# Deeper one-hot buffering: four buffer pairs and a three-chunk lead for the Vector engine in the embedding-bag counting pipeline

A Trainium2 kernel in raw Bass, reviewed for correctness before it was run.

## The reference

~~~python
import numpy as np
import jax
import jax.numpy as jnp
def _softmax(x, axis=-1):
    return jax.nn.softmax(x, axis=axis)
def _gelu(x):
    return jax.nn.gelu(x, approximate=True)
def _silu(x):
    return jax.nn.silu(x)
def _sigmoid(x):
    return jax.nn.sigmoid(x)
def _layernorm(x, axis=-1, eps=1e-05):
    m = jnp.mean(x, axis=axis, keepdims=True)
    v = jnp.var(x, axis=axis, keepdims=True)
    return (x - m) / jnp.sqrt(v + eps)
def _scatter_add(tgt, idx, src, axis=0):
    return tgt.at[idx].add(src)
def _segment_sum(src, seg, n):
    return jax.ops.segment_sum(src, seg, n)
kernel_name = 'mk_rec_standalone_d1_rec_r8_f362c4'
def setup_inputs(seed: int=0):
    np.random.seed(seed)
    _w = jnp.asarray
    def _rec_inputs():
        import jax
        import jax.numpy as jnp
        _rk = jax.random.key(seed)
        r_dense_features = -0.000520686 + 1.00062 * jax.random.normal(jax.random.fold_in(_rk, 1), (512, 512), jnp.float32)
        r_sparse_features = jax.random.randint(jax.random.fold_in(_rk, 2), (26, 512, 50), 0, 12500, jnp.int32)
        return (r_dense_features, r_sparse_features)
    r_dense_features, r_sparse_features = _rec_inputs()
    def _L0_rec_setup():
        import jax, jax.numpy as jnp
        import numpy as np
        NUM_TABLES = 26
        NUM_EMB = 12500
        EMB_DIM = 64
        DENSE_DIM = 512
        BATCH = 512
        BAG = 50
        HIDDEN_OUT = 512
        def _mlp(x, w1, b1, w2, b2):
            h = jax.nn.relu(x @ w1.T + b1)
            return jax.nn.relu(h @ w2.T + b2)
        key = jax.random.key(seed)
        ks = jax.random.split(key, 12)
        dense_features = jax.random.normal(ks[0], (BATCH, DENSE_DIM), dtype=jnp.float32)
        sparse_features = jax.random.randint(ks[1], (NUM_TABLES, BATCH, BAG), 0, NUM_EMB, dtype=jnp.int64)
        emb_tables = jax.random.normal(ks[2], (NUM_TABLES, NUM_EMB, EMB_DIM), dtype=jnp.float32) * 0.01
        d_w1 = jax.random.normal(ks[3], (DENSE_DIM, DENSE_DIM), dtype=jnp.float32) * (1.0 / np.sqrt(DENSE_DIM))
        d_b1 = jnp.zeros((DENSE_DIM,), dtype=jnp.float32)
        d_w2 = jax.random.normal(ks[4], (EMB_DIM, DENSE_DIM), dtype=jnp.float32) * (1.0 / np.sqrt(DENSE_DIM))
        d_b2 = jnp.zeros((EMB_DIM,), dtype=jnp.float32)
        feat_dim = EMB_DIM * NUM_TABLES + EMB_DIM
        o_w1 = jax.random.normal(ks[5], (HIDDEN_OUT, feat_dim), dtype=jnp.float32) * (1.0 / np.sqrt(feat_dim))
        o_b1 = jnp.zeros((HIDDEN_OUT,), dtype=jnp.float32)
        o_w2 = jax.random.normal(ks[6], (1, HIDDEN_OUT), dtype=jnp.float32) * (1.0 / np.sqrt(HIDDEN_OUT))
        o_b2 = jnp.zeros((1,), dtype=jnp.float32)
        return dict(dense_features=dense_features, sparse_features=sparse_features, emb_tables=emb_tables, d_w1=d_w1, d_b1=d_b1, d_w2=d_w2, d_b2=d_b2, o_w1=o_w1, o_b1=o_b1, o_w2=o_w2, o_b2=o_b2)
    _L0_rec_all = _L0_rec_setup()
    _L0_rec_in = {k: v for k, v in _L0_rec_all.items() if k in ('emb_tables', 'd_w1', 'd_b1', 'd_w2', 'd_b2', 'o_w1', 'o_b1', 'o_w2', 'o_b2')}
    del _L0_rec_all
    return {'r_dense_features': r_dense_features, 'r_sparse_features': r_sparse_features, 'L0_rec_emb_tables': _L0_rec_in['emb_tables'], 'L0_rec_d_w1': _L0_rec_in['d_w1'], 'L0_rec_d_b1': _L0_rec_in['d_b1'], 'L0_rec_d_w2': _L0_rec_in['d_w2'], 'L0_rec_d_b2': _L0_rec_in['d_b2'], 'L0_rec_o_w1': _L0_rec_in['o_w1'], 'L0_rec_o_b1': _L0_rec_in['o_b1'], 'L0_rec_o_w2': _L0_rec_in['o_w2'], 'L0_rec_o_b2': _L0_rec_in['o_b2']}
def reference(r_dense_features, r_sparse_features, L0_rec_emb_tables, L0_rec_d_w1, L0_rec_d_b1, L0_rec_d_w2, L0_rec_d_b2, L0_rec_o_w1, L0_rec_o_b1, L0_rec_o_w2, L0_rec_o_b2):
    import jax
    import jax.numpy as jnp
    def _L0_rec_ref(dense_features, sparse_features, emb_tables, d_w1, d_b1, d_w2, d_b2, o_w1, o_b1, o_w2, o_b2):
        import jax, jax.numpy as jnp
        import numpy as np
        NUM_TABLES = 26
        NUM_EMB = 12500
        EMB_DIM = 64
        DENSE_DIM = 512
        BATCH = 512
        BAG = 50
        HIDDEN_OUT = 512
        def _mlp(x, w1, b1, w2, b2):
            h = jax.nn.relu(x @ w1.T + b1)
            return jax.nn.relu(h @ w2.T + b2)
        dense_x = _mlp(dense_features, d_w1, d_b1, d_w2, d_b2)
        pooled = jax.vmap(lambda tbl, idx: jnp.take(tbl, idx, axis=0).sum(axis=1))(emb_tables, sparse_features)
        B = dense_features.shape[0]
        emb_x = jnp.transpose(pooled, (1, 0, 2)).reshape(B, -1)
        features = jnp.concatenate([dense_x, emb_x], axis=1)
        logits = _mlp(features, o_w1, o_b1, o_w2, o_b2)
        return logits
    y = _L0_rec_ref(r_dense_features, r_sparse_features, L0_rec_emb_tables, L0_rec_d_w1, L0_rec_d_b1, L0_rec_d_w2, L0_rec_d_b2, L0_rec_o_w1, L0_rec_o_b1, L0_rec_o_w2, L0_rec_o_b2)
    return y
_drawn_inputs = setup_inputs
def setup_inputs(seed=0):
    import zlib
    import numpy as np
    out = dict(_drawn_inputs(seed))
    spreads = {'L0_rec_d_b1': (0.0, 0.1), 'L0_rec_d_b2': (0.0, 0.1), 'L0_rec_o_b1': (0.0, 0.1)}
    factors = {}
    for name, (base, spread) in spreads.items():
        noise = np.random.default_rng([zlib.crc32(name.encode()), seed]).standard_normal(out[name].shape)
        drawn = base * np.exp(spread * noise) if base else spread * noise
        out[name] = jnp.asarray(drawn.astype(out[name].dtype))
    for name, factor in factors.items():
        out[name] = (out[name] * factor).astype(out[name].dtype)
    return out
~~~

## The kernel before

This version passed the check below.

~~~python
from contextlib import ExitStack
import concourse.bass as bass
from concourse import mybir
def embedding_bag_mlp_program(nc, dense_T, bag_index, tables, d_w1T, d_b1, d_w2T, d_b2,
                              o_w1T, o_b1, o_w2T, o_b2, logits):
    fp32, bf16 = mybir.dt.float32, mybir.dt.bfloat16
    ALU = mybir.AluOpType
    ACT = mybir.ActivationFunctionType
    AX = mybir.AxisListType
    P = 128
    T, V, E = tables.shape
    DD, B = dense_T.shape
    HID = o_w1T.shape[1]
    BAG = 50
    ROWS = -(-V // P)
    LAST = V - (P - 1) * ROWS
    HALF = P // 2
    SLOT = P
    NSLOT = B // SLOT
    PAIRS = SLOT // 2
    GROUP = 512 // ROWS
    CHUNK = 2 * GROUP
    GROUPS = [(q, min(GROUP, PAIRS - q)) for q in range(0, PAIRS, GROUP)]
    CHUNKS = [(q, min(CHUNK, PAIRS - q)) for q in range(0, PAIRS, CHUNK)]
    NC, NG = len(CHUNKS), len(GROUPS)
    AHEAD = 2
    PIECES = 7
    PW = ROWS // PIECES * E
    PIECE_AT = {(1, 1): 0, (1, 4): 1, (2, 0): 2, (2, 3): 3, (2, 5): 4, (3, 1): 5, (3, 4): 6}
    MAGIC = 1.5 * 2.0 ** 23
    KD, KH, KF = DD // P, HID // P, T * E // P
    assert ROWS % PIECES == 0 and T % 2 == 0 and NSLOT % 2 == 0 and NSLOT * NC % 2 == 0
    assert NSLOT * NG % 2 == 0 and BAG <= HALF
    ctx = ExitStack()
    with ctx:
        def sb(name, shape, dt):
            return ctx.enter_context(nc.sbuf_tensor(name, shape, dt))
        def pb(name, shape, dt=fp32):
            return ctx.enter_context(nc.psum_tensor(name, shape, dt))
        def sem(name):
            return ctx.enter_context(nc.semaphore(name))
        tab = [sb(f"table{i}", [P, ROWS * E], fp32) for i in range(2)]
        res = [sb(f"residual{i}", [P, ROWS * E], fp32) for i in range(2)]
        counts = [sb(f"counts{i}", [P, SLOT * ROWS], bf16) for i in range(2)]
        oh_hi = [sb(f"onehot_hi{i}", [P, CHUNK, P], bf16) for i in range(2)]
        oh_lo = [sb(f"onehot_lo{i}", [P, CHUNK, ROWS], bf16) for i in range(2)]
        pooled = sb("pooled", [P, NSLOT * T * E], fp32)
        idx = [sb(f"bag_index{i}", [P, B // 2], fp32) for i in range(2)]
        hi2 = [sb(f"hi_twice{i}", [P, B // 2, 2], bf16) for i in range(2)]
        lo2 = [sb(f"lo_twice{i}", [P, B // 2, 2], bf16) for i in range(2)]
        quot, hi_f = (sb(n, [P, B // 2], fp32) for n in ("quotient", "hi_float"))
        inv_rows = sb("inverse_rows", [P, 1], fp32)
        ramp = sb("ramp", [P, P], bf16)
        ident = sb("ident", [P, P], fp32)
        part_sum = [sb(f"part_sum{i}", [P, E], fp32) for i in range(2)]
        dense_x = sb("dense_x", [E, B], fp32)
        b_d1 = sb("bias_d1", [P, KH], fp32)
        b_d2 = sb("bias_d2", [E, 1], fp32)
        b_o1 = sb("bias_o1", [P, KH], fp32)
        b_o2 = sb("bias_o2", [1, 1], fp32)
        w_o2 = sb("weight_o2", [P, KH], fp32)
        out_row = hi_f[0:1, :], quot[0:1, :]
        parts = [x[:, :].bitcast(bf16) for x in tab]
        parts_h = [x.rearrange("p (w h) -> p w h", h=2) for x in parts]
        res_h = [x[:, :].bitcast(bf16).rearrange("p (w h) -> p w h", h=2) for x in res]
        pooled_s = pooled[:, :].rearrange("p (s f) -> p s f", s=NSLOT)
        xT = res[1][:, 0:KD * B].rearrange("p (k n) -> p k n", k=KD)
        w_d1 = res[1][:, KD * B:KD * (B + HID)].rearrange("p (k n) -> p k n", k=KD)
        w_d2 = res[1][:, KD * (B + HID):KD * (B + HID) + KH * E].rearrange("p (k n) -> p k n", k=KH)
        h_d = pooled[:, 0:KH * B].rearrange("p (k n) -> p k n", k=KH)
        KW = (ROWS * E) // HID
        w_a = tab[0][:, 0:KW * HID].rearrange("p (k n) -> p k n", k=KW)
        w_b = res[0][:, 0:(KF - KW) * HID].rearrange("p (k n) -> p k n", k=KF - KW)
        w_dense = res[0][0:E, (KF - KW) * HID:(KF - KW + 1) * HID]
        h_o = res[1][:, 0:KH * B].rearrange("p (k n) -> p k n", k=KH)
        KC = (KF + 1) // 2
        feat = [counts[k // KC][:, :].bitcast(fp32)[:, (k % KC) * B:(k % KC + 1) * B] for k in range(KF)]
        w_feat = [w_a[:, k, :] if k < KW else w_b[:, k - KW, :] for k in range(KF)]
        ps_cnt = [pb(f"ps_counts{i}", [P, 2, 512]) for i in range(2)]
        ps_acc = [pb(f"ps_pooled{i}", [P, 512]) for i in range(2)]
        ps_mlp = [pb(f"ps_mlp{i}", [P, 512]) for i in range(2)]
        constants = sem("constants")
        tails_zero = sem("tails_zero")
        table_loaded = [sem(f"table_loaded{i}") for i in range(2)]
        index_loaded = [sem(f"index_loaded{i}") for i in range(2)]
        index_split = sem("index_split")
        onehot_ready = sem("onehot_ready")
        group_ready = sem("group_ready")
        counts_ready = sem("counts_ready")
        residual_ready = sem("residual_ready")
        parts_ready = sem("parts_ready")
        slot_done = sem("slot_done")
        reduced = sem("reduced")
        acc_free = sem("acc_free")
        dense_loaded = sem("dense_loaded")
        weights_loaded = sem("weights_loaded")
        mlp_ready = sem("mlp_ready")
        mlp_used = sem("mlp_used")
        feat_ready = sem("feat_ready")
        feat_used = [sem(f"feat_used{i}") for i in range(2)]
        out_stored = sem("out_stored")
        GT, CT = NSLOT * NG, NSLOT * NC
        LOADS = 3 * 16
        LOOPS = T // 2 - 1
        def groups_before(s, c):
            return s * NG + min(2 * c, NG)
        block = ctx.enter_context(nc.Block())
        @block.sync
        def _(sp):
            def load_table(t, i):
                for p0, p1 in ((0, 112), (112, P - 1)):
                    sp.dma_start(tab[i][p0:p1, :],
                                 tables[t, p0 * ROWS:p1 * ROWS, :].rearrange("(p r) e -> p (r e)", r=ROWS)
                                 ).then_inc(table_loaded[i], 16)
                sp.dma_start(tab[i][P - 1:P, 0:LAST * E],
                             tables[t, (P - 1) * ROWS:V, :].rearrange("(p r) e -> p (r e)", p=1)
                             ).then_inc(table_loaded[i], 16)
            sp.wait_ge(tails_zero, 2)
            load_table(0, 0)
            with nc.allow_non_contiguous_dma(reason="bias columns, once"):
                for dst, src in ((xT, dense_T.rearrange("(k p) n -> p k n", p=P)),
                                 (w_d1, d_w1T.rearrange("(k p) n -> p k n", p=P)),
                                 (w_d2, d_w2T.rearrange("(k p) n -> p k n", p=P)),
                                 (b_d1[:, :], d_b1.rearrange("(k p) -> p k", p=P)),
                                 (b_d2[:, :], d_b2.rearrange("(p n) -> p n", n=1)),
                                 (b_o1[:, :], o_b1.rearrange("(k p) -> p k", p=P)),
                                 (b_o2[:, :], o_b2.rearrange("(p n) -> p n", n=1)),
                                 (w_o2[:, :], o_w2T.rearrange("(k p) n -> p (k n)", p=P))):
                    sp.dma_start(dst, src).then_inc(dense_loaded, 16)
            load_table(1, 1)
            with sp.Fori(0, LOOPS) as u:
                sp.wait_ge(slot_done, u * (2 * NSLOT) + NSLOT)
                load_table(u * 2 + 2, 0)
                sp.wait_ge(slot_done, u * (2 * NSLOT) + 2 * NSLOT)
                load_table(u * 2 + 3, 1)
            sp.wait_ge(slot_done, (T - 1) * NSLOT)
            for dst, src in ((w_a, o_w1T[E:E + KW * P, :].rearrange("(k p) n -> p k n", p=P)),
                             (w_b, o_w1T[E + KW * P:, :].rearrange("(k p) n -> p k n", p=P)),
                             (w_dense, o_w1T[0:E, :])):
                sp.dma_start(dst, src).then_inc(weights_loaded, 16)
            sp.wait_ge(mlp_used, 2 * KH + 3)
            for h in range(2):
                sp.dma_start(logits[h * (B // 2):(h + 1) * (B // 2), :].rearrange("b n -> n b"), out_row[h]
                             ).then_inc(out_stored, 16)
            sp.wait_ge(out_stored, 32)
        @block.gpsimd
        def _(pool):
            nc.gpsimd.iota(ramp[:, :], pattern=[[1, P]], base=0, channel_multiplier=0,
                           allow_small_or_imprecise_dtypes=True).then_inc(constants, 1)
            nc.gpsimd.memset(ident[:, :], 0.0).then_inc(constants, 1)
            pool.wait_ge(constants, 2)
            nc.gpsimd.affine_select(out=ident[:, :], in_=ident[:, :], compare_op=ALU.not_equal, fill=1.0,
                                    base=0, pattern=[[-1, P]], channel_multiplier=1).then_inc(constants, 1)
            nc.gpsimd.memset(inv_rows[:, :], 1.0 / ROWS)
            pool.drain()
            def load_index(t, i):
                pool.dma_start(idx[i][:, :], bag_index[t, :, :]).then_inc(index_loaded[i], 16)
            def split_index(t, i, turn, load):
                two = [P, B // 2, 2]
                pool.wait_ge(index_loaded[i], turn * 16 + 16)
                nc.gpsimd.tensor_tensor(quot[:, :], idx[i][:, :], inv_rows[:, :].broadcast_to([P, B // 2]), ALU.mult)
                pool.drain()
                nc.gpsimd.tensor_scalar(hi_f[:, :], quot[:, :], -(ROWS - 1) / (2.0 * ROWS), None, ALU.add)
                pool.drain()
                nc.gpsimd.tensor_scalar(quot[:, :], hi_f[:, :], MAGIC, None, ALU.add)
                pool.drain()
                nc.gpsimd.tensor_scalar(hi_f[:, :], quot[:, :], -MAGIC, None, ALU.add)
                pool.drain()
                nc.gpsimd.tensor_scalar(quot[:, :], hi_f[:, :], -float(ROWS), None, ALU.mult)
                pool.drain()
                if not (isinstance(t, int) and t < 2):
                    pool.wait_ge(onehot_ready, t * CT - CT)
                nc.gpsimd.tensor_tensor(lo2[i][:, :, :], idx[i][:, :].unsqueeze(2).broadcast_to(two),
                                        quot[:, :].unsqueeze(2).broadcast_to(two), ALU.add
                                        ).then_inc(index_split, 1)
                nc.gpsimd.tensor_copy(hi2[i][:, :, :], hi_f[:, :].unsqueeze(2).broadcast_to(two)
                                      ).then_inc(index_split, 1)
                pool.drain()
                if load:
                    load_index(t + 2, i)
            load_index(0, 0)
            load_index(1, 1)
            split_index(0, 0, 0, True)
            split_index(1, 1, 0, True)
            with pool.Fori(1, LOOPS) as u:
                split_index(u * 2, 0, u, True)
                split_index(u * 2 + 1, 1, u, True)
            split_index(T - 2, 0, LOOPS, False)
            split_index(T - 1, 1, LOOPS, False)
        @block.vector
        def _(dve):
            def onehots(t, i, n):
                k, c = divmod(n, NC)
                q0, m = CHUNKS[c]
                if n == 0:
                    dve.wait_ge(index_split, t * 2 + 2)
                if n >= 2 or not isinstance(t, int) or t >= 1:
                    dve.wait_ge(group_ready, t * GT + groups_before(*divmod(n - 1, NC)))
                col = k * PAIRS + q0
                for dst, src, w in ((oh_hi[n % 2], hi2[i], P), (oh_lo[n % 2], lo2[i], ROWS)):
                    shape = [P, m, w // 2, 2]
                    last = nc.vector.tensor_tensor(
                        dst[:, 0:m, :].rearrange("p m (w two) -> p m w two", two=2),
                        src[:, col:col + m, :].unsqueeze(2).broadcast_to(shape),
                        ramp[:, 0:w].rearrange("p (w two) -> p w two", two=2).unsqueeze(1).broadcast_to(shape),
                        ALU.is_equal)
                last.then_inc(onehot_ready, 1)
            def residual(t, i, x, turn):
                if x == 0:
                    dve.wait_ge(table_loaded[i], turn * LOADS + LOADS)
                w = slice(x * PW, (x + 1) * PW)
                nc.vector.tensor_tensor(res[i][:, w], tab[i][:, w], parts_h[i][:, w, 1], ALU.subtract
                                        ).then_inc(residual_ready, 1)
            def last_part(t, i, x):
                w = slice(x * PW, (x + 1) * PW)
                dve.wait_ge(residual_ready, t * PIECES + x + 1)
                nc.vector.tensor_tensor(parts_h[i][:, w, 0], res[i][:, w], res_h[i][:, w, 1], ALU.subtract
                                        ).then_inc(parts_ready, 1)
            def pool_slot(t, k):
                s = t * NSLOT + k
                acc = ps_acc[k % 2]
                dve.wait_ge(slot_done, s + 1)
                nc.vector.tensor_reduce(part_sum[k % 2][:, :], acc[:, 0:2 * E].rearrange("p (e h) -> p e h", h=2),
                                        AX.X, ALU.add).then_inc(reduced, 1)
                dve.wait_ge(reduced, s + 1)
                nc.vector.tensor_tensor(pooled_s[:, k, bass.ds(t * E, E)], part_sum[k % 2][:, :], acc[:, 2 * E:3 * E],
                                        ALU.add).then_inc(acc_free, 1)
            def table(t, i, turn_next, last):
                for k in range(NSLOT):
                    for p in range(NC):
                        n = (k + 1) * NC + AHEAD + p
                        x = None if last else PIECE_AT.get((k, p))
                        if x is not None:
                            residual(t + 1, 1 - i, x, turn_next)
                        if n < CT:
                            onehots(t, i, n)
                        elif not last:
                            onehots(t + 1, 1 - i, n - CT)
                        if x is not None:
                            last_part(t + 1, 1 - i, x)
                    pool_slot(t, k)
            nc.vector.memset(part_sum[0][:, :], 0.0).then_inc(acc_free, 2)
            for i in range(2):
                nc.vector.memset(tab[i][96:P, LAST * E:], 0.0).then_inc(tails_zero, 1)
            dve.wait_ge(constants, 1)
            for n in range(NC + AHEAD):
                onehots(0, 0, n)
                if n >= AHEAD:
                    residual(0, 0, n - AHEAD, 0)
                    last_part(0, 0, n - AHEAD)
            dve.wait_ge(mlp_used, KH + 1)
            with dve.Fori(0, LOOPS) as u:
                table(u * 2, 0, u, False)
                table(u * 2 + 1, 1, u + 1, False)
            table(T - 2, 0, LOOPS, False)
            table(T - 1, 1, None, True)
            for k in range(1, KF, 2):
                dve.wait_ge(feat_ready, k + 1)
                nc.vector.tensor_copy(feat[k], ps_mlp[1][:, :]).then_inc(feat_used[1], 1)
        @block.scalar
        def _(act):
            def copy_counts(t, n):
                k, g = divmod(n, NG)
                q0, m = GROUPS[g]
                out = counts[k % 2][:, :].rearrange("p (h x) -> p h x", h=2)
                act.wait_ge(group_ready, t * GT + n + 1)
                nc.scalar.activation(out[:, :, q0 * ROWS:(q0 + m) * ROWS], ps_cnt[n % 2][:, :, 0:m * ROWS],
                                     ACT.Copy).then_inc(counts_ready, 1)
            def relu(dst, ps, bias, n):
                act.wait_ge(mlp_ready, n)
                nc.scalar.activation(dst, ps, ACT.Relu, bias=bias).then_inc(mlp_used, 1)
            def table(t, last):
                for n in range(NG, GT):
                    copy_counts(t, n)
                if not last:
                    for n in range(NG):
                        copy_counts(t + 1, n)
            for n in range(NG):
                copy_counts(0, n)
            act.wait_ge(dense_loaded, 8 * 16)
            for m in range(KH):
                relu(h_d[:, m, :], ps_mlp[m % 2][:, :], b_d1[:, m:m + 1], m + 1)
            relu(dense_x[:, :], ps_mlp[KH % 2][0:E, :], b_d2[:, :], KH + 1)
            with act.Fori(0, LOOPS) as u:
                table(u * 2, False)
                table(u * 2 + 1, False)
            table(T - 2, False)
            table(T - 1, True)
            for k in range(0, KF, 2):
                act.wait_ge(feat_ready, k + 1)
                nc.scalar.activation(feat[k], ps_mlp[0][:, :], ACT.Copy).then_inc(feat_used[0], 1)
            for m in range(KH):
                relu(h_o[:, m, :], ps_mlp[m % 2][:, :], b_o1[:, m:m + 1], KH + 1 + m + 1)
            for h in range(2):
                relu(out_row[h], ps_mlp[KH % 2][0:1, h * (B // 2):(h + 1) * (B // 2)], b_o2[:, :], 2 * KH + 2)
        @block.tensor
        def _(pe):
            def count_group(t, n):
                k, g = divmod(n, NG)
                q0, m = GROUPS[g]
                c = g // 2
                ch = k * NC + c
                pe.wait_ge(onehot_ready, t * CT + ch + 1)
                if n >= 2 or not isinstance(t, int) or t >= 1:
                    pe.wait_ge(counts_ready, t * GT + n - 1)
                for q in range(m):
                    for h in range(2):
                        j = slice(h * HALF, h * HALF + BAG)
                        x = q0 + q - CHUNKS[c][0]
                        last = nc.tensor.matmul(ps_cnt[n % 2][:, h, q * ROWS:(q + 1) * ROWS],
                                                oh_hi[ch % 2][j, x, :], oh_lo[ch % 2][j, x, :],
                                                start=True, stop=True)
                last.then_inc(group_ready, 1)
            def accumulate(t, i, k, l0, l1):
                acc = ps_acc[k % 2]
                cnt = counts[k % 2][:, :].rearrange("p (b l) -> p b l", l=ROWS)
                if l0 == 0:
                    if k == 0:
                        pe.wait_ge(parts_ready, t * PIECES + PIECES)
                    pe.wait_ge(counts_ready, t * GT + (k + 1) * NG)
                    pe.wait_ge(acc_free, t * NSLOT + k + 1)
                for l in range(l0, l1):
                    e = slice(l * E, (l + 1) * E)
                    nc.tensor.matmul(acc[:, 0:2 * E], cnt[:, :, l], parts[i][:, 2 * l * E:2 * (l + 1) * E],
                                     start=(l == 0), stop=(l == ROWS - 1), skip_group_check=True)
                    last = nc.tensor.matmul(acc[:, 2 * E:3 * E], cnt[:, :, l], res_h[i][:, e, 1],
                                            start=False, stop=(l == ROWS - 1), skip_group_check=True)
                if l1 == ROWS:
                    last.then_inc(slot_done, 1)
            def table(t, i, last):
                for k in range(NSLOT):
                    for g in range(NG):
                        n = (k + 1) * NG + g
                        if n < GT:
                            count_group(t, n)
                        elif not last:
                            count_group(t + 1, n - GT)
                        accumulate(t, i, k, g * ROWS // NG, (g + 1) * ROWS // NG)
            def layer(ps, lhs, rhs, n):
                if n >= 3:
                    pe.wait_ge(mlp_used, n - 2)
                for k, (a, b) in enumerate(zip(lhs, rhs)):
                    last = nc.tensor.matmul(ps, a, b, start=(k == 0), stop=(k == len(lhs) - 1))
                last.then_inc(mlp_ready, 1)
            for n in range(NG):
                count_group(0, n)
            pe.wait_ge(dense_loaded, 8 * 16)
            for m in range(KH):
                layer(ps_mlp[m % 2][:, :], [w_d1[:, k, m * P:(m + 1) * P] for k in range(KD)],
                      [xT[:, k, :] for k in range(KD)], m + 1)
            pe.wait_ge(mlp_used, KH)
            layer(ps_mlp[KH % 2][0:E, :], [w_d2[:, k, :] for k in range(KH)],
                  [h_d[:, k, :] for k in range(KH)], KH + 1)
            with pe.Fori(0, LOOPS) as u:
                table(u * 2, 0, False)
                table(u * 2 + 1, 1, False)
            table(T - 2, 0, False)
            table(T - 1, 1, True)
            pe.wait_ge(acc_free, T * NSLOT + 2)
            pe.wait_ge(constants, 3)
            pe.wait_ge(mlp_used, KH + 1)
            for k in range(KF):
                if k >= 2:
                    pe.wait_ge(feat_used[k % 2], k // 2)
                for s in range(NSLOT):
                    last = nc.tensor.transpose(ps_mlp[k % 2][:, s * P:(s + 1) * P],
                                               pooled_s[:, s, k * P:(k + 1) * P], ident[:, :])
                last.then_inc(feat_ready, 1)
            pe.wait_ge(weights_loaded, 3 * 16)
            pe.wait_ge(feat_used[0], (KF + 1) // 2)
            pe.wait_ge(feat_used[1], KF // 2)
            for m in range(KH):
                c = slice(m * P, (m + 1) * P)
                layer(ps_mlp[m % 2][:, :], [w_dense[:, c]] + [w[:, c] for w in w_feat],
                      [dense_x[:, :]] + feat, KH + 1 + m + 1)
            pe.wait_ge(mlp_used, 2 * KH + 1)
            layer(ps_mlp[KH % 2][0:1, :], [w_o2[:, k:k + 1] for k in range(KH)],
                  [h_o[:, k, :] for k in range(KH)], 2 * KH + 2)
def kernel(r_dense_features, r_sparse_features, L0_rec_emb_tables, L0_rec_d_w1, L0_rec_d_b1, L0_rec_d_w2,
           L0_rec_d_b2, L0_rec_o_w1, L0_rec_o_b1, L0_rec_o_w2, L0_rec_o_b2):
    import concourse.bacc as bacc
    import numpy as np
    from concourse.bass_utils import run_bass_kernel_spmd
    a = np.asarray
    sparse = a(r_sparse_features)
    tables, batch, bag = sparse.shape
    by_pair = sparse.reshape(tables, batch // 128, 2, 64, bag).transpose(0, 2, 4, 1, 3)
    by_pair = np.pad(by_pair, ((0, 0), (0, 0), (0, 64 - bag), (0, 0), (0, 0)))
    arrays = {
        "dense_T": a(r_dense_features).T,
        "bag_index": by_pair.reshape(tables, 128, batch // 2),
        "tables": a(L0_rec_emb_tables),
        "d_w1T": a(L0_rec_d_w1).T,
        "d_b1": a(L0_rec_d_b1),
        "d_w2T": a(L0_rec_d_w2).T,
        "d_b2": a(L0_rec_d_b2),
        "o_w1T": a(L0_rec_o_w1).T,
        "o_b1": a(L0_rec_o_b1),
        "o_w2T": a(L0_rec_o_w2).T,
        "o_b2": a(L0_rec_o_b2),
    }
    arrays = {n: np.ascontiguousarray(x) for n, x in arrays.items()}
    nc = bacc.Bacc("TRN2", target_bir_lowering=False, num_devices=1)
    args = [nc.dram_tensor(n, x.shape, mybir.dt.from_np(x.dtype), kind="ExternalInput").ap()
            for n, x in arrays.items()]
    out = nc.dram_tensor("logits", (batch, 1), mybir.dt.float32, kind="ExternalOutput").ap()
    embedding_bag_mlp_program(nc, *args, out)
    r = run_bass_kernel_spmd(nc, [arrays], core_ids=[0])
    return r.results[0]["logits"]
~~~

## The change

The Vector engine builds one-hot chunks that TensorE multiplies into per-slot count matrices. This version gives those chunks four rotating buffer pairs instead of two and lets the Vector engine run three chunks ahead instead of two. A chunk then waits only for the matmuls of the chunk four places back, so Vector work such as the residual split and the pooling stalls TensorE less often. The prologue's residual pieces keep their old positions, at trips 2 to 8.

~~~diff
--- before.py
+++ after.py
@@ -22,9 +22,9 @@
     CHUNK = 2 * GROUP
     GROUPS = [(q, min(GROUP, PAIRS - q)) for q in range(0, PAIRS, GROUP)]
     CHUNKS = [(q, min(CHUNK, PAIRS - q)) for q in range(0, PAIRS, CHUNK)]
     NC, NG = len(CHUNKS), len(GROUPS)
-    AHEAD = 2
+    AHEAD = 3
     PIECES = 7
     PW = ROWS // PIECES * E
     PIECE_AT = {(1, 1): 0, (1, 4): 1, (2, 0): 2, (2, 3): 3, (2, 5): 4, (3, 1): 5, (3, 4): 6}
     MAGIC = 1.5 * 2.0 ** 23
@@ -41,10 +41,10 @@
             return ctx.enter_context(nc.semaphore(name))
         tab = [sb(f"table{i}", [P, ROWS * E], fp32) for i in range(2)]
         res = [sb(f"residual{i}", [P, ROWS * E], fp32) for i in range(2)]
         counts = [sb(f"counts{i}", [P, SLOT * ROWS], bf16) for i in range(2)]
-        oh_hi = [sb(f"onehot_hi{i}", [P, CHUNK, P], bf16) for i in range(2)]
-        oh_lo = [sb(f"onehot_lo{i}", [P, CHUNK, ROWS], bf16) for i in range(2)]
+        oh_hi = [sb(f"onehot_hi{i}", [P, CHUNK, P], bf16) for i in range(4)]
+        oh_lo = [sb(f"onehot_lo{i}", [P, CHUNK, ROWS], bf16) for i in range(4)]
         pooled = sb("pooled", [P, NSLOT * T * E], fp32)
         idx = [sb(f"bag_index{i}", [P, B // 2], fp32) for i in range(2)]
         hi2 = [sb(f"hi_twice{i}", [P, B // 2, 2], bf16) for i in range(2)]
         lo2 = [sb(f"lo_twice{i}", [P, B // 2, 2], bf16) for i in range(2)]
@@ -193,12 +193,12 @@
                 k, c = divmod(n, NC)
                 q0, m = CHUNKS[c]
                 if n == 0:
                     dve.wait_ge(index_split, t * 2 + 2)
-                if n >= 2 or not isinstance(t, int) or t >= 1:
-                    dve.wait_ge(group_ready, t * GT + groups_before(*divmod(n - 1, NC)))
+                if n >= 4 or not isinstance(t, int) or t >= 1:
+                    dve.wait_ge(group_ready, t * GT + groups_before(*divmod(n - 3, NC)))
                 col = k * PAIRS + q0
-                for dst, src, w in ((oh_hi[n % 2], hi2[i], P), (oh_lo[n % 2], lo2[i], ROWS)):
+                for dst, src, w in ((oh_hi[n % 4], hi2[i], P), (oh_lo[n % 4], lo2[i], ROWS)):
                     shape = [P, m, w // 2, 2]
                     last = nc.vector.tensor_tensor(
                         dst[:, 0:m, :].rearrange("p m (w two) -> p m w two", two=2),
                         src[:, col:col + m, :].unsqueeze(2).broadcast_to(shape),
@@ -244,11 +244,11 @@
                 nc.vector.memset(tab[i][96:P, LAST * E:], 0.0).then_inc(tails_zero, 1)
             dve.wait_ge(constants, 1)
             for n in range(NC + AHEAD):
                 onehots(0, 0, n)
-                if n >= AHEAD:
-                    residual(0, 0, n - AHEAD, 0)
-                    last_part(0, 0, n - AHEAD)
+                if n >= 2 and n < 9:
+                    residual(0, 0, n - 2, 0)
+                    last_part(0, 0, n - 2)
             dve.wait_ge(mlp_used, KH + 1)
             with dve.Fori(0, LOOPS) as u:
                 table(u * 2, 0, u, False)
                 table(u * 2 + 1, 1, u + 1, False)
@@ -307,9 +307,9 @@
                     for h in range(2):
                         j = slice(h * HALF, h * HALF + BAG)
                         x = q0 + q - CHUNKS[c][0]
                         last = nc.tensor.matmul(ps_cnt[n % 2][:, h, q * ROWS:(q + 1) * ROWS],
-                                                oh_hi[ch % 2][j, x, :], oh_lo[ch % 2][j, x, :],
+                                                oh_hi[ch % 4][j, x, :], oh_lo[ch % 4][j, x, :],
                                                 start=True, stop=True)
                 last.then_inc(group_ready, 1)
             def accumulate(t, i, k, l0, l1):
                 acc = ps_acc[k % 2]
~~~

## The check

The check is the build for the chip, then a run in the instruction-level simulator with its race detector on. The run must end, and the outputs must be finite and agree with the reference within bounds. The ways it can end:

A. it passes
B. a data race: two accesses to the same memory (SBUF, PSUM or DRAM) that nothing orders, a PSUM bank conflict among them
C. a semaphore race: a wait that different increments can meet, or an increment or clear that is not ordered with a wait and can change what the wait sees
D. deadlock or hang: instructions wait on each other for ever, whether the build finds the cycle, the simulator stops, or the run times out
E. NaN or inf turns up in an output or on the way
F. wrong values: finite, but they differ from the reference by more than the check allows
G. a read of memory that was never written or still holds another tile's data, or an access out of bounds
H. the build refuses the kernel: no space, an operand or instruction that the hardware rules do not allow, or a check of the builder such as low-precision accumulation
I. the chip stops the program with an error

## The review, before the run

Sizes: `ROWS`=98, `LAST`=54, `NSLOT`=4, `PAIRS`=64, `GROUP`=5, `CHUNK`=10, `NG`=13, `NC`=7, `GT`=52, `CT`=28.

**One-hot buffers (the changed resource).** The Vector engine writes `oh_hi[n % 4]` and `oh_lo[n % 4]`; TensorE reads `oh_hi[ch % 4]` and `oh_lo[ch % 4]`. The index restarts at each table, and 28 is a multiple of 4, so the rotation continues across tables. The assert only demands an even `NSLOT * NC`, but the actual number satisfies the stronger need.

Reuse: chunk n overwrites chunk n-4. The wait is `t * GT + groups_before(*divmod(n - 3, NC))`, the count of groups before chunk n-3, which covers every group of chunk n-4.
- Slot edge, n=10: `divmod(7, 7)` is (1, 0), giving 13. Chunk 6 holds only group 12, so this is exact.
- Table edge, n=0, 1, 2: `divmod` gives (-1, 4), (-1, 5), (-1, 6), so offsets -5, -3, -1. Those are the groups before the previous table's chunks 25, 26, 27: 47, 49, 51 of 52. n=3 gives 0, all of the previous table.
- First use: only n=0..3 of integer table 0 skip the wait, which are the first uses of the four buffers. No wait value is negative, because symbolic tables with small n are always t+1 ≥ 1.

The forward direction is `pe.wait_ge(onehot_ready, t * CT + ch + 1)`. The increment sits on the second (lo) instruction of the chunk, as before.

**Chunk sequence.** The prologue makes chunks 0..9. The loop starts at n = 7+3+0 = 10. Each table ends at n = 28+3+6 = 37, which is chunk 9 of the next table. Nothing is skipped or doubled. Table 25 makes its chunk 27 at (k=2, p=3), and later n are skipped by `last`. The total is 26·28 `onehot_ready` increments, as TensorE expects.

**Prologue residuals.** `if n >= 2 and n < 9` gives pieces 0..6 exactly once. `residual_ready` and `parts_ready` both reach 7. Trip n=9 adds only a one-hot chunk.

**Deadlock.** Prologue chunk 9 waits for `group_ready` ≥ 12; TensorE does 13 groups there, needing only chunks 0..6. In iteration k the last chunk is 7(k+1)+9, which waits on chunk 7(k+1)+5. TensorE does that chunk within its own slot-k iteration, before the `slot_done` that `pool_slot(t, k)` awaits. Slot-k accumulation needs `acc_free` only from slot k-2. The old wait was on the final chunk of that slot, so the new one is looser.

**Index buffers.** The next table's chunk 0 now comes at (2, 4) and waits `index_split` ≥ (t+1)·2+2. From the Vector engine, GpSimd needs only `onehot_ready` ≥ t·28 for that split, already passed. Its overwrite of `hi2`/`lo2` still waits until the same-parity table two back is consumed, whatever the lead.

**Ordering that might have leaned on the tighter wait.**
- `res` and `tab` rewrites are ordered through `table_loaded`, after the sync engine's `slot_done` wait.
- `res[1]` over the dense weights is guarded by `dve.wait_ge(mlp_used, KH + 1)`.
- `ps_acc` and `part_sum` go through `slot_done`, `reduced` and `acc_free`.
- `counts` reuse is ordered by TensorE program order and `group_ready`.

None used the one-hot reuse wait.

**Space.** Per partition: `tab`, `res` and `counts` take 150528 bytes, the one-hots 10240+7840, `pooled` 26624, the index work 8192, the rest about 3.4 KB. The sum is about 206.8 KB. The Trainium skill's "SBUF — State Buffer" page gives about 208 KiB (212992 bytes) usable, so roughly 6 KB remain. The old version already held about 197.8 KB. PSUM stays at 4+2+2 = 8 banks.

**Shapes, initialisation, numerics.** The last chunk has m=4 and TensorE reads x<4. Padding rows are not read, since `j` covers 50 partitions. The arithmetic is unchanged.

The reuse wait at the table edge, with its negative `divmod`, deserves the least trust; the numbers above close it. Space comes next.

Chances: A 93%, B 2%, C 0.5%, D 1.5%, E 0.3%, F 0.7%, G 0.5%, H 1.3%, I 0.2%.

Forecast: A

## The result

The version passed the check.

## An earlier try

An earlier version of this change gave wrong values:

~~~text
output 0 (512, 1): relative error 1.007e+00 (under 2e-2 is asked for); farthest at (118, 0): -0.016666175797581673 for 0.3213340640068054
~~~

From that version to this one:

~~~diff
--- before.py
+++ after.py
@@ -1,34 +1,409 @@
+from contextlib import ExitStack
 import concourse.bass as bass
 from concourse import mybir
-from contextlib import ExitStack
-def prog(nc, sp_idx, tables, out):
-    fp32=mybir.dt.float32
-    T,V,E=tables.shape
-    ctx=ExitStack()
+def embedding_bag_mlp_program(nc, dense_T, bag_index, tables, d_w1T, d_b1, d_w2T, d_b2,
+                              o_w1T, o_b1, o_w2T, o_b2, logits):
+    fp32, bf16 = mybir.dt.float32, mybir.dt.bfloat16
+    ALU = mybir.AluOpType
+    ACT = mybir.ActivationFunctionType
+    AX = mybir.AxisListType
+    P = 128
+    T, V, E = tables.shape
+    DD, B = dense_T.shape
+    HID = o_w1T.shape[1]
+    BAG = 50
+    ROWS = -(-V // P)
+    LAST = V - (P - 1) * ROWS
+    HALF = P // 2
+    SLOT = P
+    NSLOT = B // SLOT
+    PAIRS = SLOT // 2
+    GROUP = 512 // ROWS
+    CHUNK = 2 * GROUP
+    GROUPS = [(q, min(GROUP, PAIRS - q)) for q in range(0, PAIRS, GROUP)]
+    CHUNKS = [(q, min(CHUNK, PAIRS - q)) for q in range(0, PAIRS, CHUNK)]
+    NC, NG = len(CHUNKS), len(GROUPS)
+    AHEAD = 3
+    PIECES = 7
+    PW = ROWS // PIECES * E
+    PIECE_AT = {(1, 1): 0, (1, 4): 1, (2, 0): 2, (2, 3): 3, (2, 5): 4, (3, 1): 5, (3, 4): 6}
+    MAGIC = 1.5 * 2.0 ** 23
+    KD, KH, KF = DD // P, HID // P, T * E // P
+    assert ROWS % PIECES == 0 and T % 2 == 0 and NSLOT % 2 == 0 and NSLOT * NC % 2 == 0
+    assert NSLOT * NG % 2 == 0 and BAG <= HALF
+    ctx = ExitStack()
     with ctx:
-        idx=ctx.enter_context(nc.sbuf_tensor("idx",[128,50],mybir.dt.int32))
-        g=ctx.enter_context(nc.sbuf_tensor("g",[128,50*64],fp32))
-        o=ctx.enter_context(nc.sbuf_tensor("o",[128,4],fp32))
-        a=ctx.enter_context(nc.semaphore("a")); b=ctx.enter_context(nc.semaphore("b")); c=ctx.enter_context(nc.semaphore("c"))
-        block=ctx.enter_context(nc.Block())
+        def sb(name, shape, dt):
+            return ctx.enter_context(nc.sbuf_tensor(name, shape, dt))
+        def pb(name, shape, dt=fp32):
+            return ctx.enter_context(nc.psum_tensor(name, shape, dt))
+        def sem(name):
+            return ctx.enter_context(nc.semaphore(name))
+        tab = [sb(f"table{i}", [P, ROWS * E], fp32) for i in range(2)]
+        res = [sb(f"residual{i}", [P, ROWS * E], fp32) for i in range(2)]
+        counts = [sb(f"counts{i}", [P, SLOT * ROWS], bf16) for i in range(2)]
+        oh_hi = [sb(f"onehot_hi{i}", [P, CHUNK, P], bf16) for i in range(4)]
+        oh_lo = [sb(f"onehot_lo{i}", [P, CHUNK, ROWS], bf16) for i in range(4)]
+        pooled = sb("pooled", [P, NSLOT * T * E], fp32)
+        idx = [sb(f"bag_index{i}", [P, B // 2], fp32) for i in range(2)]
+        hi2 = [sb(f"hi_twice{i}", [P, B // 2, 2], bf16) for i in range(2)]
+        lo2 = [sb(f"lo_twice{i}", [P, B // 2, 2], bf16) for i in range(2)]
+        quot, hi_f = (sb(n, [P, B // 2], fp32) for n in ("quotient", "hi_float"))
+        inv_rows = sb("inverse_rows", [P, 1], fp32)
+        ramp = sb("ramp", [P, P], bf16)
+        ident = sb("ident", [P, P], fp32)
+        part_sum = [sb(f"part_sum{i}", [P, E], fp32) for i in range(2)]
+        dense_x = sb("dense_x", [E, B], fp32)
+        b_d1 = sb("bias_d1", [P, KH], fp32)
+        b_d2 = sb("bias_d2", [E, 1], fp32)
+        b_o1 = sb("bias_o1", [P, KH], fp32)
+        b_o2 = sb("bias_o2", [1, 1], fp32)
+        w_o2 = sb("weight_o2", [P, KH], fp32)
+        out_row = hi_f[0:1, :], quot[0:1, :]
+        parts = [x[:, :].bitcast(bf16) for x in tab]
+        parts_h = [x.rearrange("p (w h) -> p w h", h=2) for x in parts]
+        res_h = [x[:, :].bitcast(bf16).rearrange("p (w h) -> p w h", h=2) for x in res]
+        pooled_s = pooled[:, :].rearrange("p (s f) -> p s f", s=NSLOT)
+        xT = res[1][:, 0:KD * B].rearrange("p (k n) -> p k n", k=KD)
+        w_d1 = res[1][:, KD * B:KD * (B + HID)].rearrange("p (k n) -> p k n", k=KD)
+        w_d2 = res[1][:, KD * (B + HID):KD * (B + HID) + KH * E].rearrange("p (k n) -> p k n", k=KH)
+        h_d = pooled[:, 0:KH * B].rearrange("p (k n) -> p k n", k=KH)
+        KW = (ROWS * E) // HID
+        w_a = tab[0][:, 0:KW * HID].rearrange("p (k n) -> p k n", k=KW)
+        w_b = res[0][:, 0:(KF - KW) * HID].rearrange("p (k n) -> p k n", k=KF - KW)
+        w_dense = res[0][0:E, (KF - KW) * HID:(KF - KW + 1) * HID]
+        h_o = res[1][:, 0:KH * B].rearrange("p (k n) -> p k n", k=KH)
+        KC = (KF + 1) // 2
+        feat = [counts[k // KC][:, :].bitcast(fp32)[:, (k % KC) * B:(k % KC + 1) * B] for k in range(KF)]
+        w_feat = [w_a[:, k, :] if k < KW else w_b[:, k - KW, :] for k in range(KF)]
+        ps_cnt = [pb(f"ps_counts{i}", [P, 2, 512]) for i in range(2)]
+        ps_acc = [pb(f"ps_pooled{i}", [P, 512]) for i in range(2)]
+        ps_mlp = [pb(f"ps_mlp{i}", [P, 512]) for i in range(2)]
+        constants = sem("constants")
+        tails_zero = sem("tails_zero")
+        table_loaded = [sem(f"table_loaded{i}") for i in range(2)]
+        index_loaded = [sem(f"index_loaded{i}") for i in range(2)]
+        index_split = sem("index_split")
+        onehot_ready = sem("onehot_ready")
+        group_ready = sem("group_ready")
+        counts_ready = sem("counts_ready")
+        residual_ready = sem("residual_ready")
+        parts_ready = sem("parts_ready")
+        slot_done = sem("slot_done")
+        reduced = sem("reduced")
+        acc_free = sem("acc_free")
+        dense_loaded = sem("dense_loaded")
+        weights_loaded = sem("weights_loaded")
+        mlp_ready = sem("mlp_ready")
+        mlp_used = sem("mlp_used")
+        feat_ready = sem("feat_ready")
+        feat_used = [sem(f"feat_used{i}") for i in range(2)]
+        out_stored = sem("out_stored")
+        GT, CT = NSLOT * NG, NSLOT * NC
+        LOADS = 3 * 16
+        LOOPS = T // 2 - 1
+        def groups_before(s, c):
+            return s * NG + min(2 * c, NG)
+        block = ctx.enter_context(nc.Block())
+        @block.sync
+        def _(sp):
+            def load_table(t, i):
+                for p0, p1 in ((0, 112), (112, P - 1)):
+                    sp.dma_start(tab[i][p0:p1, :],
+                                 tables[t, p0 * ROWS:p1 * ROWS, :].rearrange("(p r) e -> p (r e)", r=ROWS)
+                                 ).then_inc(table_loaded[i], 16)
+                sp.dma_start(tab[i][P - 1:P, 0:LAST * E],
+                             tables[t, (P - 1) * ROWS:V, :].rearrange("(p r) e -> p (r e)", p=1)
+                             ).then_inc(table_loaded[i], 16)
+            sp.wait_ge(tails_zero, 2)
+            load_table(0, 0)
+            with nc.allow_non_contiguous_dma(reason="bias columns, once"):
+                for dst, src in ((xT, dense_T.rearrange("(k p) n -> p k n", p=P)),
+                                 (w_d1, d_w1T.rearrange("(k p) n -> p k n", p=P)),
+                                 (w_d2, d_w2T.rearrange("(k p) n -> p k n", p=P)),
+                                 (b_d1[:, :], d_b1.rearrange("(k p) -> p k", p=P)),
+                                 (b_d2[:, :], d_b2.rearrange("(p n) -> p n", n=1)),
+                                 (b_o1[:, :], o_b1.rearrange("(k p) -> p k", p=P)),
+                                 (b_o2[:, :], o_b2.rearrange("(p n) -> p n", n=1)),
+                                 (w_o2[:, :], o_w2T.rearrange("(k p) n -> p (k n)", p=P))):
+                    sp.dma_start(dst, src).then_inc(dense_loaded, 16)
+            load_table(1, 1)
+            with sp.Fori(0, LOOPS) as u:
+                sp.wait_ge(slot_done, u * (2 * NSLOT) + NSLOT)
+                load_table(u * 2 + 2, 0)
+                sp.wait_ge(slot_done, u * (2 * NSLOT) + 2 * NSLOT)
+                load_table(u * 2 + 3, 1)
+            sp.wait_ge(slot_done, (T - 1) * NSLOT)
+            for dst, src in ((w_a, o_w1T[E:E + KW * P, :].rearrange("(k p) n -> p k n", p=P)),
+                             (w_b, o_w1T[E + KW * P:, :].rearrange("(k p) n -> p k n", p=P)),
+                             (w_dense, o_w1T[0:E, :])):
+                sp.dma_start(dst, src).then_inc(weights_loaded, 16)
+            sp.wait_ge(mlp_used, 2 * KH + 3)
+            for h in range(2):
+                sp.dma_start(logits[h * (B // 2):(h + 1) * (B // 2), :].rearrange("b n -> n b"), out_row[h]
+                             ).then_inc(out_stored, 16)
+            sp.wait_ge(out_stored, 32)
         @block.gpsimd
-        def _(p):
-            p.dma_start(idx[:,:], sp_idx[0,0:128,:]).then_inc(a,16)
-            p.wait_ge(a,16)
-            for r in range(2):
-              for j in range(50):
-                nc.gpsimd.indirect_dma_start(g[:,j*64:(j+1)*64], None, tables.rearrange("t v e -> (t v) e"), bass.IndirectOffsetOnAxis(idx[:,j:j+1],0)).then_inc(b,16)
-              p.wait_ge(b,16*50*(r+1))
-            nc.gpsimd.tensor_copy(o[:,:], g[:,0:4]).then_inc(c,1)
-            p.wait_ge(c,1)
-            p.dma_start(out.rearrange("(p n) o -> p (n o)",p=128), o[:,:]).then_inc(a,16)
-            p.wait_ge(a,32)
-def kernel(r_sparse_features, L0_rec_emb_tables, **k):
-    import concourse.bacc as bacc, numpy as np
+        def _(pool):
+            nc.gpsimd.iota(ramp[:, :], pattern=[[1, P]], base=0, channel_multiplier=0,
+                           allow_small_or_imprecise_dtypes=True).then_inc(constants, 1)
+            nc.gpsimd.memset(ident[:, :], 0.0).then_inc(constants, 1)
+            pool.wait_ge(constants, 2)
+            nc.gpsimd.affine_select(out=ident[:, :], in_=ident[:, :], compare_op=ALU.not_equal, fill=1.0,
+                                    base=0, pattern=[[-1, P]], channel_multiplier=1).then_inc(constants, 1)
+            nc.gpsimd.memset(inv_rows[:, :], 1.0 / ROWS)
+            pool.drain()
+            def load_index(t, i):
+                pool.dma_start(idx[i][:, :], bag_index[t, :, :]).then_inc(index_loaded[i], 16)
+            def split_index(t, i, turn, load):
+                two = [P, B // 2, 2]
+                pool.wait_ge(index_loaded[i], turn * 16 + 16)
+                nc.gpsimd.tensor_tensor(quot[:, :], idx[i][:, :], inv_rows[:, :].broadcast_to([P, B // 2]), ALU.mult)
+                pool.drain()
+                nc.gpsimd.tensor_scalar(hi_f[:, :], quot[:, :], -(ROWS - 1) / (2.0 * ROWS), None, ALU.add)
+                pool.drain()
+                nc.gpsimd.tensor_scalar(quot[:, :], hi_f[:, :], MAGIC, None, ALU.add)
+                pool.drain()
+                nc.gpsimd.tensor_scalar(hi_f[:, :], quot[:, :], -MAGIC, None, ALU.add)
+                pool.drain()
+                nc.gpsimd.tensor_scalar(quot[:, :], hi_f[:, :], -float(ROWS), None, ALU.mult)
+                pool.drain()
+                if not (isinstance(t, int) and t < 2):
+                    pool.wait_ge(onehot_ready, t * CT - CT)
+                nc.gpsimd.tensor_tensor(lo2[i][:, :, :], idx[i][:, :].unsqueeze(2).broadcast_to(two),
+                                        quot[:, :].unsqueeze(2).broadcast_to(two), ALU.add
+                                        ).then_inc(index_split, 1)
+                nc.gpsimd.tensor_copy(hi2[i][:, :, :], hi_f[:, :].unsqueeze(2).broadcast_to(two)
+                                      ).then_inc(index_split, 1)
+                pool.drain()
+                if load:
+                    load_index(t + 2, i)
+            load_index(0, 0)
+            load_index(1, 1)
+            split_index(0, 0, 0, True)
+            split_index(1, 1, 0, True)
+            with pool.Fori(1, LOOPS) as u:
+                split_index(u * 2, 0, u, True)
+                split_index(u * 2 + 1, 1, u, True)
+            split_index(T - 2, 0, LOOPS, False)
+            split_index(T - 1, 1, LOOPS, False)
+        @block.vector
+        def _(dve):
+            def onehots(t, i, n):
+                k, c = divmod(n, NC)
+                q0, m = CHUNKS[c]
+                if n == 0:
+                    dve.wait_ge(index_split, t * 2 + 2)
+                if n >= 4 or not isinstance(t, int) or t >= 1:
+                    dve.wait_ge(group_ready, t * GT + groups_before(*divmod(n - 3, NC)))
+                col = k * PAIRS + q0
+                for dst, src, w in ((oh_hi[n % 4], hi2[i], P), (oh_lo[n % 4], lo2[i], ROWS)):
+                    shape = [P, m, w // 2, 2]
+                    last = nc.vector.tensor_tensor(
+                        dst[:, 0:m, :].rearrange("p m (w two) -> p m w two", two=2),
+                        src[:, col:col + m, :].unsqueeze(2).broadcast_to(shape),
+                        ramp[:, 0:w].rearrange("p (w two) -> p w two", two=2).unsqueeze(1).broadcast_to(shape),
+                        ALU.is_equal)
+                last.then_inc(onehot_ready, 1)
+            def residual(t, i, x, turn):
+                if x == 0:
+                    dve.wait_ge(table_loaded[i], turn * LOADS + LOADS)
+                w = slice(x * PW, (x + 1) * PW)
+                nc.vector.tensor_tensor(res[i][:, w], tab[i][:, w], parts_h[i][:, w, 1], ALU.subtract
+                                        ).then_inc(residual_ready, 1)
+            def last_part(t, i, x):
+                w = slice(x * PW, (x + 1) * PW)
+                dve.wait_ge(residual_ready, t * PIECES + x + 1)
+                nc.vector.tensor_tensor(parts_h[i][:, w, 0], res[i][:, w], res_h[i][:, w, 1], ALU.subtract
+                                        ).then_inc(parts_ready, 1)
+            def pool_slot(t, k):
+                s = t * NSLOT + k
+                acc = ps_acc[k % 2]
+                dve.wait_ge(slot_done, s + 1)
+                nc.vector.tensor_reduce(part_sum[k % 2][:, :], acc[:, 0:2 * E].rearrange("p (e h) -> p e h", h=2),
+                                        AX.X, ALU.add).then_inc(reduced, 1)
+                dve.wait_ge(reduced, s + 1)
+                nc.vector.tensor_tensor(pooled_s[:, k, bass.ds(t * E, E)], part_sum[k % 2][:, :], acc[:, 2 * E:3 * E],
+                                        ALU.add).then_inc(acc_free, 1)
+            def table(t, i, turn_next, last):
+                for k in range(NSLOT):
+                    for p in range(NC):
+                        n = (k + 1) * NC + AHEAD + p
+                        x = None if last else PIECE_AT.get((k, p))
+                        if x is not None:
+                            residual(t + 1, 1 - i, x, turn_next)
+                        if n < CT:
+                            onehots(t, i, n)
+                        elif not last:
+                            onehots(t + 1, 1 - i, n - CT)
+                        if x is not None:
+                            last_part(t + 1, 1 - i, x)
+                    pool_slot(t, k)
+            nc.vector.memset(part_sum[0][:, :], 0.0).then_inc(acc_free, 2)
+            for i in range(2):
+                nc.vector.memset(tab[i][96:P, LAST * E:], 0.0).then_inc(tails_zero, 1)
+            dve.wait_ge(constants, 1)
+            for n in range(NC + AHEAD):
+                onehots(0, 0, n)
+                if n >= 2 and n < 9:
+                    residual(0, 0, n - 2, 0)
+                    last_part(0, 0, n - 2)
+            dve.wait_ge(mlp_used, KH + 1)
+            with dve.Fori(0, LOOPS) as u:
+                table(u * 2, 0, u, False)
+                table(u * 2 + 1, 1, u + 1, False)
+            table(T - 2, 0, LOOPS, False)
+            table(T - 1, 1, None, True)
+            for k in range(1, KF, 2):
+                dve.wait_ge(feat_ready, k + 1)
+                nc.vector.tensor_copy(feat[k], ps_mlp[1][:, :]).then_inc(feat_used[1], 1)
+        @block.scalar
+        def _(act):
+            def copy_counts(t, n):
+                k, g = divmod(n, NG)
+                q0, m = GROUPS[g]
+                out = counts[k % 2][:, :].rearrange("p (h x) -> p h x", h=2)
+                act.wait_ge(group_ready, t * GT + n + 1)
+                nc.scalar.activation(out[:, :, q0 * ROWS:(q0 + m) * ROWS], ps_cnt[n % 2][:, :, 0:m * ROWS],
+                                     ACT.Copy).then_inc(counts_ready, 1)
+            def relu(dst, ps, bias, n):
+                act.wait_ge(mlp_ready, n)
+                nc.scalar.activation(dst, ps, ACT.Relu, bias=bias).then_inc(mlp_used, 1)
+            def table(t, last):
+                for n in range(NG, GT):
+                    copy_counts(t, n)
+                if not last:
+                    for n in range(NG):
+                        copy_counts(t + 1, n)
+            for n in range(NG):
+                copy_counts(0, n)
+            act.wait_ge(dense_loaded, 8 * 16)
+            for m in range(KH):
+                relu(h_d[:, m, :], ps_mlp[m % 2][:, :], b_d1[:, m:m + 1], m + 1)
+            relu(dense_x[:, :], ps_mlp[KH % 2][0:E, :], b_d2[:, :], KH + 1)
+            with act.Fori(0, LOOPS) as u:
+                table(u * 2, False)
+                table(u * 2 + 1, False)
+            table(T - 2, False)
+            table(T - 1, True)
+            for k in range(0, KF, 2):
+                act.wait_ge(feat_ready, k + 1)
+                nc.scalar.activation(feat[k], ps_mlp[0][:, :], ACT.Copy).then_inc(feat_used[0], 1)
+            for m in range(KH):
+                relu(h_o[:, m, :], ps_mlp[m % 2][:, :], b_o1[:, m:m + 1], KH + 1 + m + 1)
+            for h in range(2):
+                relu(out_row[h], ps_mlp[KH % 2][0:1, h * (B // 2):(h + 1) * (B // 2)], b_o2[:, :], 2 * KH + 2)
+        @block.tensor
+        def _(pe):
+            def count_group(t, n):
+                k, g = divmod(n, NG)
+                q0, m = GROUPS[g]
+                c = g // 2
+                ch = k * NC + c
+                pe.wait_ge(onehot_ready, t * CT + ch + 1)
+                if n >= 2 or not isinstance(t, int) or t >= 1:
+                    pe.wait_ge(counts_ready, t * GT + n - 1)
+                for q in range(m):
+                    for h in range(2):
+                        j = slice(h * HALF, h * HALF + BAG)
+                        x = q0 + q - CHUNKS[c][0]
+                        last = nc.tensor.matmul(ps_cnt[n % 2][:, h, q * ROWS:(q + 1) * ROWS],
+                                                oh_hi[ch % 4][j, x, :], oh_lo[ch % 4][j, x, :],
+                                                start=True, stop=True)
+                last.then_inc(group_ready, 1)
+            def accumulate(t, i, k, l0, l1):
+                acc = ps_acc[k % 2]
+                cnt = counts[k % 2][:, :].rearrange("p (b l) -> p b l", l=ROWS)
+                if l0 == 0:
+                    if k == 0:
+                        pe.wait_ge(parts_ready, t * PIECES + PIECES)
+                    pe.wait_ge(counts_ready, t * GT + (k + 1) * NG)
+                    pe.wait_ge(acc_free, t * NSLOT + k + 1)
+                for l in range(l0, l1):
+                    e = slice(l * E, (l + 1) * E)
+                    nc.tensor.matmul(acc[:, 0:2 * E], cnt[:, :, l], parts[i][:, 2 * l * E:2 * (l + 1) * E],
+                                     start=(l == 0), stop=(l == ROWS - 1), skip_group_check=True)
+                    last = nc.tensor.matmul(acc[:, 2 * E:3 * E], cnt[:, :, l], res_h[i][:, e, 1],
+                                            start=False, stop=(l == ROWS - 1), skip_group_check=True)
+                if l1 == ROWS:
+                    last.then_inc(slot_done, 1)
+            def table(t, i, last):
+                for k in range(NSLOT):
+                    for g in range(NG):
+                        n = (k + 1) * NG + g
+                        if n < GT:
+                            count_group(t, n)
+                        elif not last:
+                            count_group(t + 1, n - GT)
+                        accumulate(t, i, k, g * ROWS // NG, (g + 1) * ROWS // NG)
+            def layer(ps, lhs, rhs, n):
+                if n >= 3:
+                    pe.wait_ge(mlp_used, n - 2)
+                for k, (a, b) in enumerate(zip(lhs, rhs)):
+                    last = nc.tensor.matmul(ps, a, b, start=(k == 0), stop=(k == len(lhs) - 1))
+                last.then_inc(mlp_ready, 1)
+            for n in range(NG):
+                count_group(0, n)
+            pe.wait_ge(dense_loaded, 8 * 16)
+            for m in range(KH):
+                layer(ps_mlp[m % 2][:, :], [w_d1[:, k, m * P:(m + 1) * P] for k in range(KD)],
+                      [xT[:, k, :] for k in range(KD)], m + 1)
+            pe.wait_ge(mlp_used, KH)
+            layer(ps_mlp[KH % 2][0:E, :], [w_d2[:, k, :] for k in range(KH)],
+                  [h_d[:, k, :] for k in range(KH)], KH + 1)
+            with pe.Fori(0, LOOPS) as u:
+                table(u * 2, 0, False)
+                table(u * 2 + 1, 1, False)
+            table(T - 2, 0, False)
+            table(T - 1, 1, True)
+            pe.wait_ge(acc_free, T * NSLOT + 2)
+            pe.wait_ge(constants, 3)
+            pe.wait_ge(mlp_used, KH + 1)
+            for k in range(KF):
+                if k >= 2:
+                    pe.wait_ge(feat_used[k % 2], k // 2)
+                for s in range(NSLOT):
+                    last = nc.tensor.transpose(ps_mlp[k % 2][:, s * P:(s + 1) * P],
+                                               pooled_s[:, s, k * P:(k + 1) * P], ident[:, :])
+                last.then_inc(feat_ready, 1)
+            pe.wait_ge(weights_loaded, 3 * 16)
+            pe.wait_ge(feat_used[0], (KF + 1) // 2)
+            pe.wait_ge(feat_used[1], KF // 2)
+            for m in range(KH):
+                c = slice(m * P, (m + 1) * P)
+                layer(ps_mlp[m % 2][:, :], [w_dense[:, c]] + [w[:, c] for w in w_feat],
+                      [dense_x[:, :]] + feat, KH + 1 + m + 1)
+            pe.wait_ge(mlp_used, 2 * KH + 1)
+            layer(ps_mlp[KH % 2][0:1, :], [w_o2[:, k:k + 1] for k in range(KH)],
+                  [h_o[:, k, :] for k in range(KH)], 2 * KH + 2)
+def kernel(r_dense_features, r_sparse_features, L0_rec_emb_tables, L0_rec_d_w1, L0_rec_d_b1, L0_rec_d_w2,
+           L0_rec_d_b2, L0_rec_o_w1, L0_rec_o_b1, L0_rec_o_w2, L0_rec_o_b2):
+    import concourse.bacc as bacc
+    import numpy as np
     from concourse.bass_utils import run_bass_kernel_spmd
-    arrays={"s":np.ascontiguousarray(r_sparse_features),"t":np.ascontiguousarray(L0_rec_emb_tables)}
+    a = np.asarray
+    sparse = a(r_sparse_features)
+    tables, batch, bag = sparse.shape
+    by_pair = sparse.reshape(tables, batch // 128, 2, 64, bag).transpose(0, 2, 4, 1, 3)
+    by_pair = np.pad(by_pair, ((0, 0), (0, 0), (0, 64 - bag), (0, 0), (0, 0)))
+    arrays = {
+        "dense_T": a(r_dense_features).T,
+        "bag_index": by_pair.reshape(tables, 128, batch // 2),
+        "tables": a(L0_rec_emb_tables),
+        "d_w1T": a(L0_rec_d_w1).T,
+        "d_b1": a(L0_rec_d_b1),
+        "d_w2T": a(L0_rec_d_w2).T,
+        "d_b2": a(L0_rec_d_b2),
+        "o_w1T": a(L0_rec_o_w1).T,
+        "o_b1": a(L0_rec_o_b1),
+        "o_w2T": a(L0_rec_o_w2).T,
+        "o_b2": a(L0_rec_o_b2),
+    }
+    arrays = {n: np.ascontiguousarray(x) for n, x in arrays.items()}
     nc = bacc.Bacc("TRN2", target_bir_lowering=False, num_devices=1)
-    args=[nc.dram_tensor(n, x.shape, mybir.dt.from_np(x.dtype), kind="ExternalInput").ap() for n,x in arrays.items()]
-    out = nc.dram_tensor("logits", (512, 1), mybir.dt.float32, kind="ExternalOutput").ap()
-    prog(nc,*args,out)
-    return run_bass_kernel_spmd(nc, [arrays], core_ids=[0]).results[0]["logits"]
+    args = [nc.dram_tensor(n, x.shape, mybir.dt.from_np(x.dtype), kind="ExternalInput").ap()
+            for n, x in arrays.items()]
+    out = nc.dram_tensor("logits", (batch, 1), mybir.dt.float32, kind="ExternalOutput").ap()
+    embedding_bag_mlp_program(nc, *args, out)
+    r = run_bass_kernel_spmd(nc, [arrays], core_ids=[0])
+    return r.results[0]["logits"]
~~~

## Which parts matter

Each of these was run through the same check:

- the change without its part at lines 26 to 26 (from `AHEAD = 2`) of the kernel before: passed the check
- the change without its part at lines 45 to 46 (from `oh_hi = [sb(f"onehot_hi{i}", [P, CHUNK, P], bf16) for i in range(2)]`) of the kernel before: was refused by the build ("IndexError: list index out of range /   line 407, in kernel: embedding_bag_mlp_program(nc, *args, out) /   line 190, in embedding_bag_mlp_program: @block.vector")
- the change without its part at lines 197 to 200 (from `if n >= 2 or not isinstance(t, int) or t >= 1:`) of the kernel before: read memory that it had not written, or went out of bounds ("RuntimeError: Attempt to read data for sbuf tensor onehot_hi2 (id: 14) accessed memory that's uninitialized")

## Why

The change passes because its parts move together: four buffers, a writer and a reader that both use modulo 4, and a reuse wait that looks back exactly four chunks.

**Same buffer on both sides.** The Vector engine writes `oh_hi[n % 4]` and `oh_lo[n % 4]`. TensorE reads `oh_hi[ch % 4]` and `oh_lo[ch % 4]`. Both numbers restart at each table, and 28 chunks per table is a multiple of 4, so the rotation has no seam.

The run without lines 197 to 200 shows what a mismatch does. There the writer stays at modulo 2 while the reader uses modulo 4. TensorE's group 4 of table 0 has chunk number 4 // 2 = 2 and reads buffer 2, which nothing writes. The tool reports `onehot_hi2 (id: 14) accessed memory that's uninitialized`. The run without lines 45 to 46 fails earlier: a list of two is indexed modulo 4 in the Vector block.

**Reuse of a buffer.** Chunk n overwrites chunk n-4. The wait is `t * GT + groups_before(*divmod(n - 3, NC))`, the number of groups before chunk n-3, hence every group up to the end of chunk n-4.
- For n=10, `divmod(7, 7)` is (1, 0), which gives 13, the whole first slot including the lone group of chunk 6.
- For n=0, 1 and 2 of a later table, the floor division gives slot -1 and offsets -5, -3 and -1, which are counts of 47, 49 and 51 out of the previous table's 52 groups.
- Only the first four chunks of table 0 skip the wait, through `if n >= 4`, and those are first uses.

A wait built on n-4 would have covered only the chunks up to n-5, and the write could then meet TensorE's read (not run).

**Forward order.** `pe.wait_ge(onehot_ready, t * CT + ch + 1)` is unchanged, and each chunk increments once. The prologue makes chunks 0 to 9, and the loop starts at 7 + 3 = 10. Each table ends on chunk 9 of the next, and the last table stops after chunk 27. No chunk is skipped or made twice, so the total stays at 26·28.

**Prologue residual.** The loop now has ten trips, but there are only seven pieces. `if n >= 2 and n < 9` yields pieces 0 to 6. Without the upper bound, trip 9 would ask for piece 7, whose slice starts at the end of the row (not run).

**No cycle.** In slot k's pass the last chunk made is 7(k+1)+9, which waits for the groups of chunk 7(k+1)+5. In TensorE's order those groups come in slot k's own pass, before its `slot_done`. In the Vector engine's order the chunk comes before `pool_slot(t, k)`, which waits for that `slot_done`. TensorE's accumulation in slot k needs `acc_free` only from the pooling of slot k-2, which lies behind both. Neither of these two engines waits for something that comes after its own wait.

**Space.** The one-hots grow from 9040 to 18080 bytes per partition, about 206.8 thousand bytes in all. The build accepted it.

**What the evidence does not settle.** The run without line 26 passed, so the lead of three is not needed for correctness. No run isolates the offset in the wait: the run without lines 197 to 200 also reverts the writer's index and stops on that. The reader's modulo and the prologue bound were not left out in any run. The earlier try is a different program: it gathers rows and stores four raw columns. Its wrong values say nothing about this ordering.

## On a chip

The pass shows values and ordering, not that the deeper rotation makes the kernel faster, since no timing is printed. The Trainium skill's "SBUF — State Buffer" page says that a VectorE instruction with two SBUF inputs and a GpSimd instruction that reads SBUF contend for a shared port pair, where the second to issue blocks until the first finishes, and the one-hot `tensor_tensor` and `split_index` are such a pair. How that falls out on a chip is not run.

## The review in hindsight

The review was right. The deciding step was the reuse arithmetic: the wait "covers every group of chunk n-4", followed by the slot edge at n=10 and the table edge at n=0, 1 and 2, where the negative `divmod` could have gone wrong.

It also noticed that the assert demands only an even `NSLOT * NC` while the modulo-4 rotation needs a multiple of 4, and it closed that with the real number 28. Its space sum came under the limit, and the build agreed.

The left-out runs bear out the pairing it checked first: writer and reader on the same modulo, with four buffers behind them. They do not test its wait arithmetic separately, so that part still rests on the counting. No real flaw shows in the review.

## What to carry to other kernels

When a rotating buffer is deepened, change the buffer count, the writer's index, the reader's index and the reuse wait together; here a missing allocation gave an index error at build, and a writer left on the old index gave an uninitialised read. Work out the new wait with numbers at the first use, at the end of an inner group and across the outer loop's restart, and check that the number of items per outer trip is a multiple of the new depth. Then check that a prologue whose trip count grows with the lead still issues its other work exactly once.
